# A change to a kernel

A Trainium2 kernel in raw Bass. Each change is traced through the code before it is run; then its result is given, and at the end why.

## The inputs

From the reference program:

~~~python
kernel_name = 'mk_flamingo_gated_d1_seqx_r4_2a2c68'
~~~

The reference program's inputs, by name, type and shape:

~~~text
x: float32 [4, 1024, 256]
ctx_1024: float32 [4, 77, 256]
g_xattn: float32 [1]
g_ffn: float32 [1]
L0_xattn_W_q: float32 [256, 256]
L0_xattn_b_q: float32 [256]
L0_xattn_W_k: float32 [256, 256]
L0_xattn_b_k: float32 [256]
L0_xattn_W_v: float32 [256, 256]
L0_xattn_b_v: float32 [256]
L0_xattn_W_o: float32 [256, 256]
L0_xattn_b_o: float32 [256]
L0_ffn_ln_g: float32 [256]
L0_ffn_ln_b: float32 [256]
L0_ffn_Wr: float32 [256, 7]
L0_ffn_W1: float32 [7, 256, 1024]
L0_ffn_W3: float32 [7, 256, 1024]
L0_ffn_W2: float32 [7, 1024, 256]
L0_ffn_W1s: float32 [256, 1024]
L0_ffn_W3s: float32 [256, 1024]
L0_ffn_W2s: float32 [1024, 256]
~~~

## The kernel

This version passes the check below. Parts that the changes do not touch are left out, as marked.

~~~python
from contextlib import ExitStack
import concourse.bass as bass
import concourse.mybir as mybir
F32 = mybir.dt.float32
F32R = mybir.dt.float32r
I32 = mybir.dt.int32
U32 = mybir.dt.uint32
ALU = mybir.AluOpType
ACT = mybir.ActivationFunctionType
AX = mybir.AxisListType
P = 128
B, S, D = 4, 1024, 256
SK = 77
H, DH = 16, 16
FF = 1024
# ... lines 16 to 19 left out
N = 512
TT = N // P
NB = T // N
KD = D // P
NF = FF // P
NPAIR = H // 2
NG = 2
SLOT = 2 * DH
# ... lines 28 to 32 left out
WCOLS = KD * FF
PIECE = 512
NPIECE = 3 * WCOLS // PIECE
# ... lines 36 to 47 left out
NSTEP0 = WCOLS // PIECE
MAX_HEADS = ((0, 6), (6, 12), (12, 16))
class Turn:
# ... lines 51 to 53 left out
    def at(self, n):
        return isinstance(self.n, int) and self.n == n
    def next(self):
# ... lines 57 to 66 stand in the diff
    do("context")
    do("weights", 1)
    do("project_keys")
    do("keep_busy", 2, 4, "ident_ready", 1)
    do("stats_x", b)
# ... lines 72 to 105 stand in the diff
    do("stack", n)
    do("maxima", n, 0)
# ... lines 108 to 115 stand in the diff
    do("norm2", b)
    do("transpose_z", b)
    do("maxima", n, 3)
    do("keep_busy", 2, 12, "m_done", TT + 3)
def second_period(do, b):
# ... lines 121 to 135 left out
    nxt("stats_x")
    nxt("keys")
    do("scores", b, 0)
    nxt("scale_x")
    nxt("residual")
# ... lines 141 to 320 left out
def token_blocks(eng, steps):
    def do(step, *args):
        if step in steps:
            steps[step](*args)
    start, end = Turn(0, 0), Turn(NB // 2 - 1, 1)
    first_period(do, start)
    second_period(do, start.next())
    with eng.Fori(1, NB // 2 - 1) as i:
        period(do, Turn(i, 0))
        period(do, Turn(i, 1))
    period(do, Turn(NB // 2 - 1, 0))
    last_period(do, end)
# ... lines 333 to 345 left out
def feature_at(h):
    p, w = h // 2, h % 2
    return h // 8 * P + column_tile(p, w) + place_in_tile(p) * DH
# ... lines 349 to 357 left out
    return 4 if b.at(NB - 2) or b.at(NB - 1) else 3
def place_bank(b, c):
# ... lines 360 to 366 stand in the diff
def maxT_bank(b):
    return 3
# ... lines 369 to 374 left out
class Steps:
    def __init__(self, eng, sem, base):
        self.eng, self.sem, self.base, self.k = eng, sem, base, 0
# ... lines 378 to 380 left out
    def wait(self):
        self.eng.wait_ge(self.sem, self.base + self.k)
def build(nc, a, out):
# ... lines 384 to 386 left out
    def sb(name, shape, dt=F32):
        return ctx.enter_context(nc.sbuf_tensor(name, shape, dt))
# ... lines 389 to 399 left out
    W0 = ar(0, 2, 3, WCOLS)
    W1_ = ar(48, 2, 3, WCOLS)
# ... lines 402 to 405 left out
    kst = ar(96, NPAIR, 2, SK)
    kbd = ar(101, KD, 8, SK)
    hTs = [ar(130, 2, KD, N), ar(106, 2, KD, N)]
    gT = ar(114, 2, RING, N)
    ctx_s = ar(114, 2, KD, B * SK)
    k_s = ar(119, 2, KD, B * SK)
# ... lines 412 to 415 left out
    def af(off_kb, *dims):
        n = 1
        for d in dims:
            n *= d
        v = AF[:, off_kb * KB:off_kb * KB + n]
        names = "abcd"[:len(dims)]
        if len(dims) == 1:
            return v
        return v.rearrange(f"p ({' '.join(names)}) -> p {' '.join(names)}", **dict(zip(names, dims)))
    xb = [af(0, TT, D), af(4, TT, D)]
    prob = [af(8, 2, N), af(12, 2, N), af(20, 2, N), sb("probabilities", [P, 2, N])]
    vst = af(16, H, SLOT)
    vall = af(24, B, D)
    x1 = [af(28, TT, D), af(32, TT, D)]
    zb = af(36, TT, D)
    att = zb.rearrange("p a b -> p (a b)").rearrange("p (k n) -> p k n", k=KD)
    sil = [af(40, N), af(42, N)]
    xn = af(44, TT, D)
    gf = sb("hidden", [P, 2, N])
    stage = [af(0, WCOLS), af(8, WCOLS)]
    xg = [af(16, NR, D), af(22, NR, D)]
    ye = af(28, NR, D)
    by_token = [gf[:, j].rearrange("p (c f) -> p c f", f=SLOT) for j in range(2)]
    rden = [sb("recip_den0", [P, N // SLOT]), sb("recip_den1", [P, N // SLOT])]
# ... lines 440 to 449 stand in the diff
    bvb = af(39, D)[0:SK]
    small = sb("small_inputs", [P, NSMALL])
# ... lines 452 to 456 left out
    passed = sb("all_set", [P, 1])
# ... lines 458 to 469 left out
    bank = [ctx.enter_context(nc.psum_tensor(f"bank{j}", [P, 512], F32)) for j in range(8)]
    kscr = nc.dram_tensor("k_scratch", (2, D, B * SK), F32).ap()
# ... lines 472 to 492 left out
        return ar(96 if b.at(NB - 1) else 64, TP, RT).rearrange("p (c t) r -> p c t r", t=g.nt)
    def one_hot_values(b, c):
        g = Group(b)
        return ar(100 if b.at(NB - 1) else 68, TP, 3, NSL).rearrange("p (c t) k s -> p c t k s", t=g.nt)
# ... lines 497 to 503 stand in the diff
    dve_s1 dve_s2 choose_step slot_step table_step r_onehots r_counts counts_read r_totals rexp_done gates_ready r_const
    oh_row oh_column gate_parts oh_val placed place_added tok_next
    gather_idx gathered0 gathered1 scattered ye_free
    xeT_ready xe_hi xe_f xe_lo sidx_ready gw_ready""".split()
    sig = {n: sem(n) for n in names}
    stage_loaded = [sig["stage_loaded0"], sig["stage_loaded1"]]
    shared_loaded = [sig[f"shared_loaded{j}"] for j in range(3)]
    x_loaded = [sig["x_loaded0"], sig["x_loaded1"]]
    out_stored = [sig["out_stored0"], sig["out_stored1"]]
    gathered = [sig["gathered0"], sig["gathered1"]]
    x_rows = a["x"].rearrange("b s d -> (b s) d").rearrange("(n t p) d -> n p t d", t=TT, p=P)
    z_rows = zscr.rearrange("(n t p) d -> n p t d", t=TT, p=P)
# ... lines 516 to 521 left out
    wsv = [a["L0_ffn_W1s"].rearrange("(k p) f -> p k f", p=P),
# ... lines 523 to 527 left out
        before = 16 if buf == 0 else 0
# ... lines 529 to 531 left out
    def apart(eng):
        eng.sem_inc(sig["passed"], 1)
    block = ctx.enter_context(nc.Block())
    @block.sync
    def _(sp):
        sp.sem_inc(out_stored[1], 16)
        def load_attention(j, end, loaded):
            sp.dma_start(watt_stage[:, j:end], a["att"][:, j:end]).then_inc(loaded, 16)
        sp.dma_start(ctx_f.rearrange("p k b t -> p (k b t)"), a["ctx"]).then_inc(sig["ctx_loaded"], 16)
        load_attention(1, 2, sig["wk_loaded"])
        sp.dma_start(xb[0], x_rows[0]).then_inc(x_loaded[0], 16)
        sp.dma_start(small[:, :], a["small"]).then_inc(sig["small_loaded"], 16)
        load_attention(0, 1, sig["wq_loaded"])
        load_attention(2, 4, stage_loaded[0])
# ... lines 546 to 574 stand in the diff
                if not b.at(0):
                    sp.wait_ge(sig["m_done"], b.n * TT)
                    kd = kscr.rearrange("s (g j d) (b t) -> s j d g b t", g=KD, j=8, b=B)
# ... lines 578 to 583 stand in the diff
                for base, part in ((0, 0), (32, 0), (64, 1)):
                    for w in range(2):
                        sp.dma_start(kst[base + 16 * w:base + 16 * w + 16, :, w, :].bitcast(F32), ks[part, w, :, :, bt, :])\
                          .then_inc(sig["kst_loaded"], 16)
        def stack_queries(b):
            sp.wait_ge(sig["qh_ready"], (b.n + 1) * KD)
            if b.at(1):
                sp.wait_ge(sig["scores_ready"], NPAIR)
            for r in range(4):
                for base in (0, 64):
                    sp.dma_start(qst[base:base + 32, r::4, :].bitcast(F32), q_of(b)[32 * r:32 * r + 32, 0].bitcast(F32)).then_inc(sig["qst_loaded"], 16)
            sp.wait_ge(sig["ql_ready"], (b.n + 1) * KD)
            for r in range(4):
                sp.dma_start(qst[32:64, r::4, :].bitcast(F32), q_of(b)[32 * r:32 * r + 32, 1].bitcast(F32)).then_inc(sig["qst_loaded"], 16)
        def stack_maxima(b):
            sp.wait_ge(sig["mtr_ready"], b.n + 1)
            for r0, r1, loaded in ((0, 2, sig["qst_loaded"]), (2, NPAIR, sig["qst_rest_loaded"])):
                sp.dma_start(qst[96:112, r0:r1, :].bitcast(F32),
                             mtr[:, :].bitcast(F32).unsqueeze(1).broadcast_to([H, r1 - r0, N])).then_inc(loaded, 16)
        def store_z(b):
            sp.wait_ge(sig["z_ready"], (b.n + 1) * TT)
            sp.dma_start(z_rows[b.n], zb).then_inc(sig["z_stored"], 16)
            if not (b.at(NB - 2) or b.at(NB - 1)):
                sp.dma_start(xb[b.c], x_rows[b.n + 2]).then_inc(x_loaded[b.c], 16)
        def store_out(b):
            if b.at(NB - 1):
                return
            sp.wait_ge(sig["acc_done"], (b.n + 1) * TT)
            sp.dma_start(out_rows[b.n], x1[b.c]).then_inc(out_stored[b.c], 16)
        def load_weights(e):
            for j in range(3):
                sp.wait_ge(sig["wsplit_lo"], (e.n * 3 + 3 + j) * NSTEP0)
                buf, _ = matrix(e, j)
                sp.dma_start(stage[buf].rearrange("p (k f) -> p k f", k=wv[j].shape[2]), wv[j][e.n])\
# ... lines 618 to 625 left out
        token_blocks(sp, {"bias_keys": first_keys, "keys": load_keys, "stack": stack_queries,
                          "stack_maxima": stack_maxima, "norm2": first_weights, "more_shared": more_shared,
                          "shared_out": store_out})
        with_experts(sp, expert)
        for c in range(2):
            sp.wait_ge(out_stored[c], 16 * NB // 2 + 16 * c)
        sp.wait_ge(sig["scattered"], 16 * NR * E)
    @block.gpsimd
    def _(pool):
        st = Steps(pool, sig["pool_const"], 0)
        def do(ins):
            st.did(ins)
            st.wait()
        pool.sem_inc(sig["ye_free"], 1)
        pool.sem_inc(sig["wsplit_lo"], 2)
# ... lines 641 to 645 left out
        pool.sem_inc(sig["placed"], 1)
        pool.sem_inc(sig["place_added"], 1)
# ... lines 648 to 654 stand in the diff
                              pattern=[[-1, H], [0, SK]], channel_multiplier=1))
        pool.memset(passed[:, :], 0.0).then_inc(sig["zeros_ready"], 1)
        do(pool.memset(nhalf[:, :], -0.5))
        do(pool.memset(mones[:, :], 1.0))
        do(pool.affine_select(out=lower[:, :], in_=mones[:, :], compare_op=ALU.is_gt, fill=0.0, base=0,
                              pattern=[[1, P]], channel_multiplier=-1))
        do(pool.memset(vst[0:SK], 1.0))
        pool.memset(passed[:, :], 0.0).then_inc(sig["ones_ready"], 1)
        def stats_x(b):
# ... lines 664 to 669 left out
        def residual(b):
# ... lines 671 to 674 left out
        def weights(first):
            if first < 2:
                return
            for j in range(2, 4):
                pool.wait_ge(sig["wsplit_hi"], j + 1)
                pool.tensor_tensor(wat[:, 1, j], watt_stage[:, j], wat[:, 0, j].bitcast(F32), ALU.subtract)\
                    .then_inc(sig["wsplit_lo"], 1)
            pool.wait_ge(sig["wr_hi"], 1)
            pool.tensor_tensor(wrs[:, :, E:2 * E], wrf, wrs[:, :, 0:E].bitcast(F32), ALU.subtract).then_inc(sig["wr_ready"], 1)
        def split_shared(first, last):
            for n in range(first, last):
                m, col, h = n // NSTEP0, n % NSTEP0 * PIECE, n // 2
# ... lines 687 to 694 stand in the diff
            for k in range(KD):
                pool.wait_ge(sig["ah_ready"], b.n * KD + k + 1)
# ... lines 697 to 699 left out
        def first_values():
            pool.wait_ge(sig["v_ready"], B)
            pool.tensor_copy(vst[0:SK, :, 0:DH], vall[0:SK, 0, :].rearrange("t (h d) -> t h d", d=DH))\
                .then_inc(sig["vst_ready"], 1)
        def stationary_values(b):
            if b.c == 0 and not b.at(0):
                pool.wait_ge(sig["pv_done"], b.n * NPAIR)
                pool.tensor_copy(vst[0:SK, :, 0:DH], vall[0:SK, b.i, :].rearrange("t (h d) -> t h d", d=DH))\
                    .then_inc(sig["vst_ready"], 1)
        def norm2(b):
# ... lines 710 to 712 left out
            pool.tensor_scalar(vs[1][:, :], mv[1][:, :, 1], 1.0 + EPS, EPS * EPS, ALU.mult, ALU.add)\
# ... lines 714 to 716 left out
        def route_const():
            pool.memset(r_cum[:, :, :, :], 0.0).then_inc(sig["r_const"], 1)
            pool.iota(r_col[:, :], pattern=[[1, NSL]], base=-8 * NR, channel_multiplier=0,
                      allow_small_or_imprecise_dtypes=True).then_inc(sig["r_const"], 1)
            pool.memset(r_tab[:, :, :, :], 0.0).then_inc(sig["r_const"], 1)
            pool.iota(r_em8[:, :], pattern=[[1, E]], base=-8, channel_multiplier=0,
                      allow_small_or_imprecise_dtypes=True).then_inc(sig["r_const"], 1)
            pool.iota(r_tok[:, :, :], pattern=[[0, 2], [P, TP]], base=1, channel_multiplier=1,
                      allow_small_or_imprecise_dtypes=True).then_inc(sig["r_const"], 1)
            pool.iota(r_iota[:, :], pattern=[[1, P]], base=0, channel_multiplier=0,
                      allow_small_or_imprecise_dtypes=True).then_inc(sig["r_const"], 1)
            pool.iota(r_steps[:, :], pattern=[[RT, NR - 1]], base=RT, channel_multiplier=0,
                      allow_small_or_imprecise_dtypes=True).then_inc(sig["r_const"], 1)
            pool.iota(r_slot[:, :], pattern=[[RT, NR]], base=0, channel_multiplier=1,
                      allow_small_or_imprecise_dtypes=True).then_inc(sig["r_const"], 1)
        def split_pieces(part):
            for n in range(part * 4, min(part * 4 + 4, POOL_PIECES)):
                m, j = n // 4, n % 4
                cols = slice(j * PIECE, (j + 1) * PIECE)
                pool.wait_ge(sig["wsplit_hi"], 4 * NSTEP0 + n + 1)
                pool.tensor_tensor(W1_[:, 1, m, cols], stage[matrix(Turn(0, 0), m)[0]][:, cols],
                                   W1_[:, 0, m, cols].bitcast(F32), ALU.subtract).then_inc(sig["wsplit_lo"], 1)
        def onehot_values(b, c):
# ... lines 740 to 742 left out
            wide = lambda v: v[:, cs, g.tiles].unsqueeze(3).broadcast_to([P, nc, g.nt, NSL])
# ... lines 744 to 749 left out
            pool.tensor_tensor(v[:, :, :, 0], v[:, :, :, 2].bitcast(F32), wide(r_tok), ALU.mult)\
                .then_inc(sig["oh_val"], 1)
            if c == 0:
                pool.wait_ge(sig["gates_ready"], g.n + 2)
                apart(pool)
                pool.tensor_scalar(r_gh[:, :, g.tiles], r_g[:, :, g.tiles], 1.0, None, ALU.mult).then_inc(sig["gate_parts"], 1)
# ... lines 756 to 758 left out
            pool.tensor_tensor(v[:, :, :, 1], v[:, :, :, 2].bitcast(F32), wide(r_gh.bitcast(F32)), ALU.mult)\
# ... lines 760 to 762 left out
            pool.tensor_tensor(v[:, :, :, 2], v[:, :, :, 2].bitcast(F32), wide(r_gl), ALU.mult)\
# ... lines 764 to 772 left out
                    .then_inc(gathered[e.c], 16)
        def first_gather():
# ... lines 775 to 781 stand in the diff
        for c in range(2):
            pool.wait_ge(out_stored[c], 16 * NB // 2 + 16 * c)
# ... lines 784 to 798 left out
    def _(act):
        def split_attention(j):
            act.copy(wat[:, 0, j], watt_stage[:, j]).then_inc(sig["wsplit_hi"], 1)
        def context():
            act.wait_ge(sig["ctx_loaded"], 16)
            act.copy(ctx_s[:, 0], ctx_f.rearrange("p k b t -> p k (b t)")).then_inc(sig["ctx_hi"], 1)
        def weights(first):
            if first == 1:
                act.wait_ge(sig["wk_loaded"], 16)
                split_attention(1)
            elif first == 0:
                act.wait_ge(sig["wq_loaded"], 16)
# ... lines 811 to 816 left out
        def bias_keys():
            act.wait_ge(sig["small_loaded"], 16)
            for k in range(KD):
                act.wait_ge(sig["kps_ready"], k + 1)
                act.activation(k_s[:, 0, k], bank[k][:, 0:B * SK], ACT.Identity, bias=bk[:, k:k + 1])\
                   .then_inc(sig["k_hi"], 1)
        def split_shared(h):
            act.wait_ge(shared_loaded[h % 3], 16 * (h // 3 + 1))
            for j in range(2):
# ... lines 826 to 837 stand in the diff
            for k in range(KD):
                act.wait_ge(sig["xT_ready"], b.n * KD + k + 1)
                act.copy(xT[:, 0, k], bank[6 + k][:, :]).then_inc(sig["xh_ready"], 1)
        def queries_out(b):
            for k in range(KD):
                act.wait_ge(sig["q_ready"], b.n * KD + k + 1)
                act.activation(q_of(b)[:, 0, k], bank[queries_bank(b) + k][:, :], ACT.Identity, bias=bq[:, k:k + 1])\
                   .then_inc(sig["qh_ready"], 1)
        def maxima_T(b):
            act.wait_ge(sig["mT_ready"], b.n + 1)
            if b.at(1):
                act.wait_ge(sig["qst_loaded"], 16 * NQST)
                act.wait_ge(sig["qst_rest_loaded"], 16)
            act.copy(mtr[:, :], bank[maxT_bank(b)][0:H, :]).then_inc(sig["mtr_ready"], 1)
# ... lines 852 to 857 stand in the diff
            for w in range(2):
                last = act.activation(prob[p % 4][0:SK, w], bank[2 * (p % 2) + w][0:SK, :], ACT.Exp, scale=DH ** -0.5)
            last.then_inc(sig["exp_done"], 1)
# ... lines 861 to 881 left out
        def hidden_hi(b, f):
            act.wait_ge(sig["gmul_done"], b.n * NF + f + 1)
            act.copy(gT[:, 0, f % RING], gf[:, f % 2]).then_inc(sig["gh_ready"], 1)
# ... lines 885 to 906 left out
        def first_pieces(part):
            if part == 2:
                act.wait_ge(sig["placed"], NB)
            for n in range(4 * part, 4 * part + 4):
# ... lines 911 to 918 left out
                act.wait_ge(sig["acc_done"], NB * TT)
                act.dma_start(out_rows[b.n], x1[b.c]).then_inc(out_stored[b.c], 16)
# ... lines 921 to 927 stand in the diff
                           "gate_exps": gate_exps, "first_pieces": first_pieces,
                           "first_tokens": first_tokens, "shared_out": store_last})
        def expert(e):
            base = NB * NF + e.n * 2 * NF
            for n in range(2 * NF + 1):
                if n >= 1:
                    act.wait_ge(sig["gmul_done"], base + n)
                    act.copy(gT[:, 0, (n - 1) % RING, 0:HALF], gf[:, (n - 1) % 2, 0:HALF]).then_inc(sig["gh_ready"], 1)
                if n < 2 * NF:
                    act.wait_ge(sig["a_ready"], base + n + 1)
                    act.activation(sil[n % 2][:, 0:HALF], bank[2 * (n % 2)][:, 0:HALF], ACT.Silu)\
                       .then_inc(sig["sil_done"], 1)
                if not e.at(E - 1) and n < NPIECE:
# ... lines 941 to 945 left out
    def _(dve):
        def context():
# ... lines 948 to 950 left out
        def weights(first):
            if first < 2:
                dve.wait_ge(sig["wsplit_hi"], 2 - first)
                dve.tensor_tensor(wat[:, 1, first], watt_stage[:, first], wat[:, 0, first].bitcast(F32), ALU.subtract)\
                   .then_inc(sig["wkq_lo"], 1)
        def bias_keys():
            for k in range(KD):
                dve.wait_ge(sig["k_hi"], k + 1)
# ... lines 959 to 964 stand in the diff
                dve.wait_ge(sig["vps_ready"], b // 2 * 2 + 2)
                dve.tensor_tensor(vall[0:SK, b], bank[6 + b // 2][0:SK, b % 2 * D:b % 2 * D + D], bvb[:, :], ALU.add)\
                   .then_inc(sig["v_ready"], 1)
        def norm_stats(st, which, src, ready):
# ... lines 969 to 972 left out
            for t in range(TT):
                last = dve.bn_aggr(mv[which][:, t], stt[which][:, t])
                if t < TT - 1:
                    st.did(last)
            last.then_inc(ready, 1)
        def stats_x(b):
# ... lines 979 to 983 left out
        def scale_x(b):
            if b.at(2):
                dve.wait_ge(sig["wsplit_lo"], 4 * NSTEP0)
# ... lines 987 to 989 left out
            for t in range(TT):
                dve.tensor_scalar(xn[:, t], xb[b.c][:, t], mv[0][:, t, 0:1], rstd[0][:, t:t + 1], ALU.subtract, ALU.mult)\
# ... lines 992 to 997 left out
        def queries_out(b):
            for k in range(KD):
                dve.wait_ge(sig["qh_ready"], b.n * KD + k + 1)
# ... lines 1001 to 1003 left out
        def maxima(b, t):
            dve.wait_ge(sig["m_ready"], b.n * TT + t + 1)
            for j, (h0, h1) in enumerate(MAX_HEADS):
                last = dve.tensor_reduce(mx[:, t, h0:h1],
                                         bank[max_banks(b, t)[j]][:, 0:(h1 - h0) * SK].rearrange("p (h t) -> p h t", t=SK), AX.X, ALU.max)
            last.then_inc(sig["m_done"], 1)
            if b.at(0) and t == 0:
                dve.wait_ge(sig["consts_loaded"], 32)
                dve.wait_ge(sig["tanh_done"], 2)
                dve.tensor_scalar(tbo[:, :], tbo[:, :], tgx[:, 0:1], None, ALU.mult).then_inc(sig["tbo_ready"], 1)
# ... lines 1014 to 1019 stand in the diff
                dve.wait_ge(sig["zT_ready"], KD)
            both = normed.rearrange("p (c f) -> p c f", f=SLOT)
            for g in range(2):
                dve.wait_ge(sig["pv_done"], b.n * NPAIR + 4 * half + 2 * g + 2)
                dve.transpose(gf[:, g], bank[pv_bank(b, 4 * half + 2 * g)][:, :]).then_inc(sig["pv_read"], 1)
                dve.wait_ge(sig["pv_read"], b.n * 4 + 2 * half + g + 1)
                st.did(dve.reciprocal(rden[g][:, :], by_token[g][:, :, DH]))
                st.wait()
                st.did(dve.tensor_tensor(both[:, :, g * DH:(g + 1) * DH], by_token[g][:, :, 0:DH],
                                         rden[g][:, :].unsqueeze(2).broadcast_to([P, N // SLOT, DH]), ALU.mult))
            st.wait()
            assert st.k == 4
            dve.transpose(att[:, half], normed[:, :]).then_inc(sig["attn_done"], 1)
# ... lines 1033 to 1039 stand in the diff
                dve.wait_ge(sig["oproj_ready"], b.n * TT + (t // 2 * 2 + 2 if b.at(0) else t + 1))
                dve.scalar_tensor_tensor(out=x1[b.c][:, t], in0=bank[project_bank(b, t)][:, project_at(b, t):project_at(b, t) + D],
                                         scalar=tgx[:, 0:1], in1=xb[b.c][:, t], op0=ALU.mult, op1=ALU.add)\
# ... lines 1043 to 1047 left out
        def norm2(b):
# ... lines 1049 to 1051 left out
            for t in range(TT):
                dve.tensor_scalar(zb[:, t], x1[b.c][:, t], mv[1][:, t, 0:1], rstd[1][:, t:t + 1], ALU.subtract, ALU.mult)\
                   .then_inc(sig["z_ready"], 1)
        def transpose_z(b):
            for k in range(KD):
                dve.wait_ge(sig["hl_ready"], b.n * KD + k)
                dve.wait_ge(sig["hh_ready"], b.n * KD + k + 1)
                dve.tensor_scalar(hf[:, :], bank[z_bank(b) + k][:, :], lng[:, k:k + 1], lnb[:, k:k + 1], ALU.mult, ALU.add)\
# ... lines 1060 to 1071 left out
        def hidden_lo(b, f):
            dve.wait_ge(sig["gh_ready"], b.n * NF + f + 1)
            dve.tensor_tensor(gT[:, 1, f % RING], gf[:, f % 2], gT[:, 0, f % RING].bitcast(F32), ALU.subtract)\
# ... lines 1075 to 1097 left out
            def do(ins):
                st.did(ins)
                st.wait()
# ... lines 1101 to 1127 left out
        def counted(b):
            g = Group(b)
            dve.wait_ge(sig["r_counts"], g.n + 1)
            dve.tensor_tensor(r_inc[:, :, g.tiles],
                              bank[count_bank(b)][:, 0:2 * g.nt * E].rearrange("p (c t e) -> p c t e", c=2, e=E),
                              r_oh[:, :, g.tiles], ALU.mult).then_inc(sig["counts_read"], 1)
        def positions(b):
            g = Group(b)
            st = Steps(dve, sig["slot_step"], g.n * NPOSITION)
            def do(ins):
                st.did(ins)
                st.wait()
# ... lines 1140 to 1159 left out
            dve.tensor_tensor(gate[:, 1], gate[:, 0], e2, ALU.mult).then_inc(sig["gates_ready"], 1)
# ... lines 1161 to 1181 left out
        def table():
            st = Steps(dve, sig["table_step"], 0)
            def do(ins):
                st.did(ins)
                st.wait()
            dve.wait_ge(sig["r_totals"], 1)
            do(dve.tensor_tensor(r_mask[0:RT], r_slot[0:RT].unsqueeze(1).broadcast_to([RT, E, NR]),
                                 bank[3][0:RT, 0:E].unsqueeze(2).broadcast_to([RT, E, NR]), ALU.is_ge))
            dve.wait_ge(sig["place_added"], NB + 1)
            second = r_mask[0:RT].rearrange("p e r -> p (e r)").unsqueeze(1).broadcast_to([RT, 3, NSL])
            do(dve.tensor_tensor(r_tab[0:RT, 1], r_tab[0:RT, 1], second, ALU.mult))
# ... lines 1193 to 1198 left out
            do(dve.tensor_scalar(r_tab[0:RT, 1, 1], r_tab[0:RT, 1, 0], 0.0, 2.0 * T, ALU.is_lt, ALU.mult))
            do(dve.tensor_tensor(tabs[0:RT, :], r_tab[0:RT, 1, 0], r_tab[0:RT, 1, 1], ALU.add))
        def xe_lo(e, g):
# ... lines 1202 to 1206 left out
            dve.tensor_scalar(hf[:, 0:HALF], ps[:, 0:HALF], lng[:, k:k + 1], lnb[:, k:k + 1], ALU.mult, ALU.add)\
# ... lines 1208 to 1214 left out
        def last_pieces(b, f):
            if b.at(NB - 1) and 1 <= f <= NPIECE - POOL_PIECES:
                n = POOL_PIECES + f - 1
                m, j = n // 4, n % 4
                cols = slice(j * PIECE, (j + 1) * PIECE)
                dve.wait_ge(sig["wsplit_lo"], 4 * NSTEP0 + n)
# ... lines 1221 to 1227 stand in the diff
                           "hidden": hidden_lo, "choose": choose, "counted": counted,
                           "positions": positions, "one_hots": one_hots, "place": place, "table": table, "first_tokens": first_tokens})
# ... lines 1230 to 1232 left out
        def split_piece(e, n):
            m, j = n // 4, n % 4
            buf, _ = matrix(e, m)
            dve.wait_ge(sig["wsplit_hi"], e.n * NPIECE + 4 * NSTEP0 + n + 1)
            w = W1_ if e.c == 0 else W0
            cols = slice(j * PIECE, (j + 1) * PIECE)
            dve.tensor_tensor(w[:, 1, m, cols], stage[buf][:, cols], w[:, 0, m, cols].bitcast(F32), ALU.subtract)\
               .then_inc(sig["wsplit_lo"], 1)
        def y_out(e, half):
# ... lines 1242 to 1246 left out
            for t in range(NR // 2):
                dve.wait_ge(sig["acc_ready"], T // P + (e.n * 2 + half) * (NR // 2) + t + 1)
                r = half * (NR // 2) + t
                dve.tensor_scalar(ye[0:RT, r, :], bank[4 + t][0:RT, 0:D], gw[e.c][0:RT, r:r + 1], None, ALU.mult)\
                   .then_inc(sig["acc_done"], 1)
        def expert(e):
            base = NB * NF + e.n * 2 * NF
# ... lines 1254 to 1258 left out
            for n in range(2 * NF + 1):
                if n >= 1:
                    dve.wait_ge(sig["gh_ready"], base + n)
                    dve.tensor_tensor(gT[:, 1, (n - 1) % RING, 0:HALF], gf[:, (n - 1) % 2, 0:HALF],
                                      gT[:, 0, (n - 1) % RING, 0:HALF].bitcast(F32), ALU.subtract)\
                       .then_inc(sig["gl_ready"], 1)
                if n < 2 * NF:
                    dve.wait_ge(sig["b_ready"], base + n + 1)
                    dve.wait_ge(sig["sil_done"], base + n + 1)
                    dve.wait_ge(sig["gl_ready"], base + max(n - 1, 0))
                    dve.tensor_tensor(gf[:, n % 2, 0:HALF], bank[2 * (n % 2) + 1][:, 0:HALF], sil[n % 2][:, 0:HALF],
                                      ALU.mult).then_inc(sig["gmul_done"], 1)
# ... lines 1271 to 1279 left out
    def _(pe):
# ... lines 1281 to 1284 left out
        def project_keys():
            pe.wait_ge(sig["ctx_lo"], 1)
            pe.wait_ge(sig["wkq_lo"], 1)
            for m in range(KD):
                for k in range(KD):
                    last = three(bank[m][:, 0:B * SK], [wat[:, j, 1, k, m * P:(m + 1) * P] for j in range(2)],
                                 [ctx_s[:, j, k] for j in range(2)], k == 0, k == KD - 1)
                last.then_inc(sig["kps_ready"], 1)
        def project_values():
            pe.wait_ge(sig["wsplit_lo"], NSTEP0 - 1)
            pe.wait_ge(sig["xl_ready"], KD)
            for b in range(B):
                for k in range(KD):
                    last = three(bank[6 + b // 2][0:SK, b % 2 * D:b % 2 * D + D],
                                 [ctx_s[:, j, k, b * SK:(b + 1) * SK] for j in range(2)],
                                 [wat[:, j, 2, k] for j in range(2)], k == 0, k == KD - 1)
                last.then_inc(sig["vps_ready"], 1)
# ... lines 1302 to 1305 left out
        def transpose_x(b):
            if b.at(0):
                pe.wait_ge(sig["ident_ready"], 1)
            if b.at(1):
                pe.wait_ge(sig["v_ready"], B)
            elif not b.at(0):
# ... lines 1312 to 1314 left out
            for k in range(KD):
# ... lines 1316 to 1319 left out
                mm.then_inc(sig["xT_ready"], 1)
        def queries(b):
# ... lines 1322 to 1324 left out
            elif not b.at(1):
# ... lines 1326 to 1330 left out
                mm.then_inc(sig["q_ready"], 1)
        def maxima(b, t):
# ... lines 1333 to 1341 stand in the diff
                if t == 0:
                    pe.wait_ge(sig["qh_ready"], 2 * KD)
                if t == 1:
                    pe.wait_ge(sig["pv_read"], 4)
            else:
                pe.wait_ge(sig["m_done"], b.n * TT + t)
                if t == 0:
# ... lines 1349 to 1355 stand in the diff
                        pe.wait_ge(sig["place_added"], b.n - 1)
            for j, (h0, h1) in enumerate(MAX_HEADS):
                for k in range(KD):
                    g0, g1 = max(h0, 8 * k), min(h1, 8 * k + 8)
                    if g0 < g1:
                        mm = pe.matmul(bank[max_banks(b, t)[j]][:, (g0 - h0) * SK:(g1 - h0) * SK], q_of(b)[:, 0, k, t * P:(t + 1) * P],
                                       kbd[:, k, g0 - 8 * k:g1 - 8 * k, :], start=True, stop=True)
            mm.then_inc(sig["m_ready"], 1)
        def maxima_T(b):
            pe.wait_ge(sig["m_done"], (b.n + 1) * TT)
            for t in range(TT):
                mm = pe.transpose(bank[maxT_bank(b)][0:H, t * P:(t + 1) * P], mx[:, t], ident[:, :])
            mm.then_inc(sig["mT_ready"], 1)
        def pv(b, p):
            if p == 0:
                if b.at(0):
                    pe.wait_ge(sig["ones_ready"], 1)
                pe.wait_ge(sig["vst_ready"], b.i + 1)
# ... lines 1374 to 1376 left out
            elif b.at(1):
                if p == 4:
                    pe.wait_ge(sig["lg_done"], 1)
            elif p == 4:
                pe.wait_ge(sig["acc_done"], (b.n - 1) * TT)
            pe.wait_ge(sig["exp_done"], b.n * NPAIR + p + 2)
            for q in (p, p + 1):
                for w in range(2):
                    at = column_tile(q, w)
                    mm = pe.matmul(bank[pv_bank(b, p)][at:at + SLOT, :], vst[0:SK, 2 * q + w, :], prob[q % 4][0:SK, w],
                                   start=True, stop=True)
            mm.then_inc(sig["pv_done"], 2)
        def pair_scores(b, p):
            for w in range(2):
                mm = pe.matmul(bank[2 * (p % 2) + w][0:SK, :], kst[0:112, p, w, :], qst[0:112, p, :], start=True, stop=True)
            mm.then_inc(sig["scores_ready"], 1)
        def first_scores(b):
            pe.wait_ge(sig["qst_loaded"], (b.n + 1) * 16 * NQST)
            if b.c == 0:
                pe.wait_ge(sig["kst_loaded"], (b.i + 1) * 96)
            if b.at(0):
                pe.wait_ge(sig["m_done"], TT)
# ... lines 1399 to 1404 left out
        def scores(b, half):
            if half == 0:
                pe.wait_ge(sig["qst_rest_loaded"], (b.n + 1) * 16)
# ... lines 1408 to 1419 left out
        def project(b):
            pe.wait_ge(sig["al_ready"], (b.n + 1) * KD)
            if b.at(0):
                pe.wait_ge(sig["wsplit_lo"], NSTEP0)
# ... lines 1424 to 1435 left out
        def transpose_z(b):
            if b.at(NB - 1):
                pe.wait_ge(sig["counts_read"], NPAIRS + 1)
            elif not b.at(0):
                pe.wait_ge(sig["m_done"], (b.n + 1) * TT + 1)
# ... lines 1441 to 1462 left out
        def up(b, f):
            if b.at(0) and f == 0:
                pe.wait_ge(sig["wsplit_lo"], 4 * NSTEP0)
# ... lines 1466 to 1530 left out
        def expert(e):
            base = NB * NF + e.n * 2 * NF
            w = W1_ if e.c == 0 else W0
            def down(n):
                half, f = n // NF, n % NF
                pe.wait_ge(sig["gl_ready"], base + n + 1)
# ... lines 1537 to 1543 left out
            pe.wait_ge(sig["wsplit_lo"], e.n * NPIECE + 4 * NSTEP0 + NPIECE)
            pe.wait_ge(sig["xe_lo"], e.n * 4 + 2)
            pe.wait_ge(sig["gmul_done"], base)
            pe.wait_ge(sig["gmul_done"], NB * NF)
            for n in range(2 * NF):
# ... lines 1549 to 1551 left out
                if n >= 2:
                    pe.wait_ge(sig["gmul_done"], base + n - 1)
# ... lines 1554 to 1596 left out
~~~

## The check

Each version is built for the chip and then run in the instruction-level simulator with its race detector on. The run must end, and the outputs must be finite and agree with the reference within bounds. A version can fail by a data race, a semaphore race, a deadlock, NaN or inf, wrong values, a read of memory that it has not written, or a refusal by the build. The simulator fills memory that was never written with NaN and refuses most reads of bytes that still belong to an earlier tile.

## Change 1, to the kernel above

~~~diff
--- before.py
+++ after.py
@@ -57,10 +57,6 @@
         return Turn(self.i, 1) if self.c == 0 else Turn(self.i + 1, 0)
     def prev(self):
         return Turn(self.i, 0) if self.c == 1 else Turn(self.i - 1, 1)
-def norm(do, b):
-    do("stats_x", b)
-    do("scale_x", b)
-    do("residual", b)
 def first_period(do, b):
     n = b.next()
     do("keep_busy", 2, 18, "ident_ready", 1)
@@ -72,34 +68,34 @@
     do("weights", 0)
     do("scale_x", b)
     do("bias_keys")
+    do("more_shared")
     do("transpose_x", b)
+    do("spread_keys")
     do("weights", 2)
     do("keep_busy", 2, 4, "ident_ready", 1)
     do("queries", b)
     do("keep_busy", 3, 4, "ident_ready", 1)
     do("queries_out", b)
     do("keys", b)
-    do("residual", b)
     do("stack", b)
-    do("shared_weights")
+    do("shared_hi", 0, 6)
+    do("shared_lo", 0, 6)
     for t in range(TT):
         do("maxima", b, t)
         if t == 1:
             do("keep_busy", 6, 4, "xl_ready", KD)
-        if t == 2:
-            do("project_values")
+    do("project_values")
     do("maxima_T", b)
     do("keep_busy", 4, 8, "m_done", TT)
     do("stack_maxima", b)
-    do("more_shared")
+    do("stats_x", n)
     do("values_out")
-    norm(do, n)
+    do("shared_lo", 6, NPIECE)
+    do("scale_x", n)
+    do("residual", b)
     do("first_scores", b)
     do("transpose_x", n)
-    do("route_const")
     do("scores", b, 0)
-    do("shared_hi", 3, 5)
-    do("shared_lo", 6, 10)
     do("queries", n)
     do("scores", b, 1)
     do("queries_out", n)
@@ -108,8 +104,8 @@
     do("maxima", n, 1)
     do("attention_hi", b)
     do("project", b)
-    do("shared_hi", 5, 6)
-    do("shared_lo", 10, NPIECE)
+    do("residual", n)
+    do("route_const")
     do("project_out", b)
     do("maxima", n, 2)
     do("keep_busy", 3, 18, "m_done", TT + 2)
@@ -360,7 +356,7 @@
     return 3 if c == 1 else 5
 def max_banks(b, t):
     if b.at(0):
-        return (0, 1, 2) if t % 2 else (3, 4, 5)
+        return (3, 4, 5) if t % 2 else (0, 1, 2)
     if b.at(1):
         return (3, 4, 5) if t % 2 else (0, 1, 2)
     return 3, 4, 5
@@ -440,10 +436,12 @@
     normed = sb("normed_heads", [P, N])
     hf = normed
     watt_stage = af(8, 4, 2 * D)
-    sh_stage = [af(kb, WCOLS // 2) for kb in (32, 40, 28, 32, 40, 44)]
+    sh_stage = [v.rearrange("p a n -> p (a n)") for v in (prob[2], prob[3], gf)] + \
+        [af(kb, WCOLS // 2) for kb in (32, 40, 28)]
     ctx_f = af(36, KD, B, SK)
     ident = sb("ident", [P, P])
     mones = sb("ones", [P, P])
+    own_head = sb("rows_of_head", [P, 8])
     lower = sb("earlier_tokens", [P, P])
     lgs = prob[3][0:2 * E, 0]
     tbo = af(19, D)
@@ -497,7 +495,7 @@
     names = """passed consts_loaded small_loaded ctx_loaded wk_loaded wq_loaded stage_loaded0 stage_loaded1 shared_loaded0 shared_loaded1 shared_loaded2 x_loaded0 x_loaded1 ident_ready zeros_ready ones_ready pool_const
     tanh_done wkq_lo wsplit_hi wsplit_lo tbo_ready ctx_hi ctx_lo wr_hi wr_ready kps_ready k_hi k_lo k_stored vps_ready v_ready
     mv_ready rstd_pre rstd_ready xn_ready xb_ready xT_ready xh_ready xl_ready q_ready qh_ready ql_ready
-    qst_loaded qst_rest_loaded kst_loaded kbd_loaded vst_ready m_ready m_done mT_ready mtr_ready
+    qst_loaded qst_rest_loaded kst_loaded kbd_spread heads_ready kbd_loaded vst_ready m_ready m_done mT_ready mtr_ready
     scores_ready exp_done pv_done pv_read norm_step attn_done ah_ready al_ready oproj_ready x1_ready mv2_ready rstd2_pre rstd2_ready
     z_ready z_stored zT_ready hh_ready hf_ready hl_ready lg_ready lgs_ready lgT_ready lg_low lg_done
     a_ready b_ready sil_done gmul_done gh_ready gl_ready acc_ready acc_done out_stored0 out_stored1
@@ -546,29 +544,19 @@
         sp.dma_start(bvb[:, :], a["L0_xattn_b_v"].partition_broadcast(SK)).then_inc(sig["consts_loaded"], 16)
         sp.dma_start(tbo[:, :], a["L0_xattn_b_o"].partition_broadcast(P)).then_inc(sig["consts_loaded"], 16)
         sp.dma_start(xb[1], x_rows[1]).then_inc(x_loaded[1], 16)
-        def load_shared(h):
-            if h >= 3:
-                sp.wait_ge(sig["wsplit_lo"], NSTEP0 + 2 * (h - 2))
-            if h == 5:
-                sp.wait_ge(sig["xT_ready"], 2 * KD)
-            m, part = h // 2, h % 2
-            kk = wsv[m].shape[1] // 2
-            sp.dma_start(sh_stage[h].rearrange("p (k f) -> p k f", k=kk), wsv[m][:, part * kk:(part + 1) * kk])\
-              .then_inc(shared_loaded[h % 3], 16)
-        for h in range(3):
-            load_shared(h)
+        def load_shared(first, last):
+            for h in range(first, last):
+                m, part = h // 2, h % 2
+                kk = wsv[m].shape[1] // 2
+                sp.dma_start(sh_stage[h].rearrange("p (k f) -> p k f", k=kk), wsv[m][:, part * kk:(part + 1) * kk])\
+                  .then_inc(shared_loaded[h % 3], 16)
+        load_shared(0, 3)
         def first_keys():
-            sp.wait_ge(sig["zeros_ready"], 1)
-            sp.wait_ge(sig["k_hi"], KD)
-            for j in range(8):
-                sp.dma_start(kbd[16 * j:16 * j + 16, :, j, :].bitcast(F32), k_s[16 * j:16 * j + 16, 0, :, 0:SK].bitcast(F32))\
-                  .then_inc(sig["kbd_loaded"], 16)
             sp.wait_ge(sig["k_lo"], KD)
             for j in range(2):
                 sp.dma_start(kscr[j].rearrange("(k p) t -> p k t", p=P), k_s[:, j].bitcast(F32)).then_inc(sig["k_stored"], 16)
         def more_shared():
-            for h in range(3, 6):
-                load_shared(h)
+            load_shared(3, 6)
         def load_keys(b):
             if b.c == 0:
                 bt = b.i
@@ -578,6 +566,8 @@
                     for j in range(8):
                         sp.dma_start(kbd[16 * j:16 * j + 16, :, j, :].bitcast(F32), kd[0, j, :, :, bt, :])\
                           .then_inc(sig["kbd_loaded"], 16)
+                if b.at(0):
+                    sp.wait_ge(sig["zeros_ready"], 1)
                 sp.wait_ge(sig["k_stored"], 32)
                 sp.wait_ge(sig["scores_ready"], b.n * NPAIR)
                 ks = kscr.rearrange("s (r w d) (b t) -> s w d r b t", w=2, d=DH, b=B)
@@ -648,7 +638,11 @@
         do(pool.memset(ident[:, :], 0.0))
         pool.affine_select(out=ident[:, :], in_=ident[:, :], compare_op=ALU.not_equal, fill=1.0, base=0,
                            pattern=[[-1, P]], channel_multiplier=1).then_inc(sig["ident_ready"], 1)
-        do(pool.memset(kbd.bitcast(F32), 0.0))
+        do(pool.memset(own_head[:, :], 1.0))
+        do(pool.affine_select(out=own_head[:, :], in_=own_head[:, :], compare_op=ALU.is_ge, fill=0.0, base=0,
+                              pattern=[[-DH, 8]], channel_multiplier=1))
+        pool.affine_select(out=own_head[:, :], in_=own_head[:, :], compare_op=ALU.is_ge, fill=0.0, base=DH - 1,
+                           pattern=[[DH, 8]], channel_multiplier=-1).then_inc(sig["heads_ready"], 1)
         kneg = kst[96:112].rearrange("p a b t -> p (a b) t")
         do(pool.memset(kst.bitcast(F32), 0.0))
         do(pool.affine_select(out=kneg, in_=kneg.bitcast(F32), compare_op=ALU.not_equal, fill=-1.0, base=0,
@@ -687,8 +681,6 @@
                 pool.wait_ge(sig["wsplit_hi"], NSTEP0 + n + 1)
                 pool.tensor_tensor(W0[:, 1, m, col:col + PIECE], sh_stage[h][:, n % 2 * PIECE:(n % 2 + 1) * PIECE],
                                    W0[:, 0, m, col:col + PIECE].bitcast(F32), ALU.subtract).then_inc(sig["wsplit_lo"], 1)
-        def shared_weights():
-            split_shared(0, 6)
         def attention_lo(b, half):
             if half == 0:
                 return
@@ -775,7 +767,7 @@
             pool.wait_ge(sig["z_stored"], 16 * NB)
             gather(Turn(0, 0))
             gather(Turn(0, 1))
-        token_blocks(pool, {"stats_x": stats_x, "residual": residual, "weights": weights, "shared_weights": shared_weights,
+        token_blocks(pool, {"stats_x": stats_x, "residual": residual, "weights": weights,
                             "shared_lo": split_shared, "values_out": first_values, "scores": attention_lo, "stack": stationary_values, "norm2": norm2,
                             "route_const": route_const, "first_pieces": split_pieces, "one_hots": onehot_values,
                             "table": first_gather})
@@ -826,12 +818,9 @@
                 m, col = h // 2, (h % 2 * 2 + j) * PIECE
                 act.copy(W0[:, 0, m, col:col + PIECE], sh_stage[h][:, j * PIECE:(j + 1) * PIECE])\
                    .then_inc(sig["wsplit_hi"], 1)
-        def shared_weights():
+        def shared_hi(first, last):
             act.activation(tgx[:, :], gx, ACT.Tanh).then_inc(sig["tanh_done"], 1)
             act.activation(tgf[:, :], gy, ACT.Tanh).then_inc(sig["tanh_done"], 1)
-            for h in range(3):
-                split_shared(h)
-        def shared_hi(first, last):
             for h in range(first, last):
                 split_shared(h)
         def transpose_x(b):
@@ -852,6 +841,8 @@
         def exps(b, p):
             if b.at(0) and p == 0:
                 act.wait_ge(sig["wsplit_lo"], NSTEP0)
+            if b.at(0) and (p == 2 or p == 3):
+                act.wait_ge(sig["wsplit_lo"], NSTEP0 + 2 * (p - 1))
             act.wait_ge(sig["scores_ready"], b.n * NPAIR + p + 1)
             if p >= 4:
                 act.wait_ge(sig["pv_done"], b.n * NPAIR + (p - 4) // 2 * 2 + 2)
@@ -921,7 +912,7 @@
         def first_tokens(half):
             for g in range(2 * half, 2 * half + 2):
                 xe_hi(Turn(0, 0), g)
-        token_blocks(act, {"context": context, "weights": weights, "bias_keys": bias_keys, "shared_weights": shared_weights, "shared_hi": shared_hi,
+        token_blocks(act, {"context": context, "weights": weights, "bias_keys": bias_keys, "shared_hi": shared_hi,
                            "hidden": hidden_hi, "first_scores": first_scores, "scores": scores, "attention_hi": attention_hi,
                            "transpose_x": transpose_x, "queries_out": queries_out, "maxima_T": maxima_T,
                            "transpose_z": transpose_z, "logits": logits, "up": up, "last_hidden": last_hidden,
@@ -959,6 +950,12 @@
                 dve.scalar_tensor_tensor(out=k_s[:, 1, k], in0=bank[k][:, 0:B * SK], scalar=bk[:, k:k + 1],
                                          in1=k_s[:, 0, k].bitcast(F32), op0=ALU.add, op1=ALU.subtract)\
                    .then_inc(sig["k_lo"], 1)
+        def spread_keys():
+            dve.wait_ge(sig["heads_ready"], 1)
+            dve.wait_ge(sig["k_hi"], KD)
+            dve.tensor_tensor(kbd, k_s[:, 0, :, 0:SK].bitcast(F32).unsqueeze(2).broadcast_to([P, KD, 8, SK]),
+                              own_head[:, :].unsqueeze(1).unsqueeze(3).broadcast_to([P, KD, 8, SK]), ALU.mult)\
+               .then_inc(sig["kbd_spread"], 1)
         def values_out():
             dve.wait_ge(sig["consts_loaded"], 32)
             for b in range(B):
@@ -1014,6 +1011,8 @@
         def scores(b, half):
             st = Steps(dve, sig["norm_step"], (b.n * NG + half) * 4)
             dve.wait_ge(sig["z_stored"], b.n * 16)
+            if b.at(0):
+                dve.wait_ge(sig["wsplit_lo"], NSTEP0 + 6)
             if b.at(1):
                 dve.wait_ge(sig["hl_ready"], KD)
                 dve.wait_ge(sig["gl_ready"], 2)
@@ -1033,7 +1032,7 @@
         def project_out(b):
             st = Steps(dve, sig["dve_s2"], b.n * 7)
             if b.at(0):
-                dve.wait_ge(sig["wsplit_lo"], NSTEP0 + 6)
+                dve.wait_ge(sig["wsplit_lo"], 4 * NSTEP0)
             dve.wait_ge(sig["xb_ready"], (b.n + 1) * TT)
             dve.wait_ge(out_stored[b.c], b.i * 16 + 16 * b.c)
             for t in range(TT):
@@ -1221,7 +1220,7 @@
                 dve.wait_ge(sig["wsplit_hi"], 4 * NSTEP0 + n + 1)
                 dve.tensor_tensor(W1_[:, 1, m, cols], stage[matrix(Turn(0, 0), m)[0]][:, cols],
                                   W1_[:, 0, m, cols].bitcast(F32), ALU.subtract).then_inc(sig["wsplit_lo"], 1)
-        token_blocks(dve, {"context": context, "weights": weights, "bias_keys": bias_keys, "values_out": values_out,
+        token_blocks(dve, {"context": context, "weights": weights, "bias_keys": bias_keys, "values_out": values_out, "spread_keys": spread_keys,
                            "stats_x": stats_x, "scale_x": scale_x, "scores": scores, "transpose_x": transpose_x,
                            "project_out": project_out, "queries_out": queries_out, "norm2": norm2, "transpose_z": transpose_z, "logits_T": logits_T,
                            "maxima": maxima, "up": up, "last_hidden": last_hidden, "shared_out": shared_out,
@@ -1333,9 +1332,11 @@
             if b.at(0):
                 if t == 0:
                     pe.wait_ge(sig["k_lo"], KD)
+                    pe.wait_ge(sig["qh_ready"], KD)
+                    pe.wait_ge(sig["kbd_spread"], 1)
+                elif t == 1:
                     pe.wait_ge(sig["ql_ready"], KD)
-                    pe.wait_ge(sig["kbd_loaded"], 128)
-                elif t >= 2:
+                else:
                     pe.wait_ge(sig["m_done"], t - 1)
             elif b.at(1):
                 pe.wait_ge(sig["m_done"], TT + max(t - 1, 0))
@@ -1349,7 +1350,7 @@
                     pe.wait_ge(sig["x1_ready"], b.n * TT)
                     pe.wait_ge(sig["ql_ready"], (b.n + 1) * KD)
                     if b.c == 0:
-                        pe.wait_ge(sig["kbd_loaded"], (b.i + 1) * 128)
+                        pe.wait_ge(sig["kbd_loaded"], b.i * 128)
                 if t == 1:
                     pe.wait_ge(sig["lg_done"], b.n)
                     if b.c == 1:
~~~

### Trace

1. The hunks, in order.
 - `norm` goes and the first period is reordered: `more_shared`, `spread_keys`, `shared_hi 0,6`, `shared_lo 0,6` and `6,NPIECE`, `residual`, `route_const` and `project_values` move.
 - `max_banks(0, t)` swaps its bank triples.
 - `sh_stage` becomes `prob[2]`, `prob[3]`, `gf`, then AF 32, 40, 28; `own_head` is new.
 - New semaphores are `kbd_spread` and `heads_ready`.
 - `load_shared` loses its waits, and `first_keys` loses its zeros wait and its kbd DMAs.
 - `load_keys` gains `zeros_ready`.
 - Pool builds `own_head` instead of zeroing kbd, and DVE gains `spread_keys`.
 - ACT merges the tanhs into `shared_hi`, and `exps` gets waits for p = 2, 3.
 - DVE `scores` and `project_out` change thresholds, and PE `maxima` changes its waits.

2. kbd: who writes its zeros now? `spread_keys` writes the whole of `kbd`, [128, 2, 8, 77], as key × `own_head`. The mask is 1 where p − 16j ≥ 0 and 15 − p + 16j ≥ 0. Partition 0 keeps column 0, partition 37 column 2, partition 127 column 7. Pool's three steps are separated by `do`, and the last increments `heads_ready`, for which DVE waits. `k_hi` ≥ 2 covers both halves of the key. Both inputs are in SBUF from partition 0, with three free dims each, which the three-3-D layout holds. PE waits for `kbd_spread` before t = 0. Complete and ordered.

3. Does the kbd count still match? Block 0 no longer adds 128 to `kbd_loaded`. Block 2 (i = 1) loads eight DMAs, 128, and PE waits `b.i * 128` = 128. Block 4 waits 256 after two rounds. The constants agree. `kst` is still protected from Pool's fills: `load_keys(0)` waits `zeros_ready`, which follows them.

4. Banks of the first maxima. t = 0 now writes banks 0-2; banks 0 and 1 were read by `bias_keys`, and PE waits `k_lo` ≥ 2, which follows both the ACT and the DVE read. t = 1 writes 3-5; the block-0 queries sit in banks 4 and 5, and `ql_ready` ≥ 2 closes their readers. t = 2 waits `m_done` ≥ 1 for banks 0-2, and t = 3 waits 2. `maxima_T` in bank 3 waits `m_done` ≥ 4. These close.

5. Stage reuse. WCOLS = 2·1024 = 2048, so a half is 1024 floats, 4 KiB, and NSTEP0 = 4. `wsplit_lo` starts at 2 and gains 2 from the attention pieces, so piece n brings it to 5 + n. Pieces 0 and 1 read `prob[2]`: `exps(0, 2)` waits 4 + 2 = 6. Pieces 2 and 3 read `prob[3]`: p = 3 waits 8. Pieces 4 and 5 read `gf`: DVE `scores` waits 10 before its transpose. AF 28 is `x1[0]`, and `project_out` waits 16, all twelve pieces. AF 40 is `sil`; PE `up` waits 16 before `a_ready` can let ACT write it. Each low piece follows its high piece through `wsplit_hi`. AF 32 is `x1[1]`, written in a later `project_out`. No overwrite is found.

6. Can the new order stop? ACT's `shared_hi(0, 6)` needs loads 3 to 5, which SP issues after `first_keys`, needing only `k_lo`. Pool's first six low pieces follow ACT's high pieces. `values_out` needs `project_values`, which follows the four maxima; those need only DVE, K and Q. `tanh_done` reaches 2 at the start of `shared_hi`, called once. `tbo_ready` then serves `residual`, whose body is left out. No cycle appears in the printed lines.

7. Now the waits deleted from `load_shared`. Three semaphores serve six loads: `.then_inc(shared_loaded[h % 3], 16)`. ACT waits `act.wait_ge(shared_loaded[h % 3], 16 * (h // 3 + 1))`: for h = 0, `shared_loaded0` ≥ 16; for h = 3, ≥ 32. Loads 0-2 now have buffers distinct from loads 3-5, so the bytes need no wait. Does the semaphore need one?

8. Before, load 3 waited `wsplit_lo` ≥ 4 + 2 = 6. That meant Pool's pieces 0 and 1 were done, hence ACT's copies, hence ACT had already passed `shared_loaded0` ≥ 16. The deleted line thus kept load 3's increments away from the wait for load 0. After the change SP issues loads 0-2, runs `first_keys`, which waits only `k_lo` ≥ 2, starts two stores to `kscr` and issues loads 3-5.

9. Does `k_lo` imply that load 0 landed? `k_lo` comes from DVE after `kps_ready`, which depends on `ctx_loaded`, `wk_loaded` and `small_loaded`. None is an increment of `shared_loaded0`, and no printed SP line waits on a shared semaphore. ACT reaches its first shared wait in `shared_hi`, after `queries_out`, so its place proves nothing to SP either.

10. Does sharing the SP queue order them? The Trainium skill's DMA page says completion is not FIFO per issuing engine, that a DMA's 16 increments come from engines finishing independently, and that two DMAs in flight on one semaphore let a wait for the first pass through the second's increments. Concretely, load 0 may have posted 10 while load 3 posts 6: the count is 16 and ACT reads `prob[2]` before its last bytes land. Pairs 1/4 and 2/5 have the same shape. For h = 3 the wait of 32 needs both totals, so only the first three waits are ambiguous. Elsewhere in the printed code loads on a reused semaphore either are waited for as a total (`qst_loaded`, `kst_loaded`) or are issued after the earlier wait was met (`x_loaded`).

11. Remaining places. Pool's `residual(n)` and `route_const` come after `attention_lo`; the bodies that decide `residual`'s waits are left out. `transpose_x(1)` waits `v_ready` ≥ 4 before banks 6 and 7, and `values_out` still precedes it. `own_head` is 32 bytes a partition. Nothing further is raised.

12. Weighing: data, banks and counts close. The open place is `shared_loaded0..2`, where increments of loads 3-5 can meet the ≥ 16 waits meant for loads 0-2 because the `wsplit_lo` wait in `load_shared` is gone. That lack of order exists on every schedule, even if the early loads usually land in time. The forecast is a report on the semaphore; the remaining doubt is whether the detector credits one queue's DMAs with an order.

Verdict before the run: it fails with a semaphore race (chance of passing: 27 in 100).

### Result

The version failed with a semaphore race.

~~~text
SemaphoreRace: Activation (I-1103) waits for semaphore $108 shared_loaded0 >= 16, which can be met by SP (I-62) (incremented it to 16) and also by SP (I-68) (incremented it to 32): on hardware the wait may pass after either.
~~~

## Trying a fix

Steps 7 to 10 already found this fault. SP (I-62) fits load 0 and SP (I-68) load 3, both on `shared_loaded0`, and Activation (I-1103) is the `>= 16` wait for `h` = 0. The repair makes SP see load `h - 3` complete before it issues load `h`.

~~~diff
--- before.py
+++ after.py
@@ -547,4 +547,6 @@
         def load_shared(first, last):
             for h in range(first, last):
+                if h >= 3:
+                    sp.wait_ge(shared_loaded[h % 3], 16)
                 m, part = h // 2, h % 2
                 kk = wsv[m].shape[1] // 2
~~~

Each later load is now issued after all 16 increments of the earlier load on its semaphore, so ACT's wait for 16 can only be met by that earlier load. All three pairs are covered. The new waits depend only on loads SP has already issued, so they add no cycle, and the early placement of `more_shared` stays. No semaphore or byte is added. The remaining risk is a second fault in left-out bodies such as `residual`. Chance of passing: 77 in 100.

The patched version passed the check.

The run confirms that the semaphore race is gone and that no other fault shows in the check; the patched version was not run on a chip. The patch cures the fault for all three pairs, though no run tested one pair alone. It gives up the overlap of loads 3 to 5 with the load each is paired with, and SP's later steps stand behind those waits. The printed code shows no other place to mend.

## Why change 1 failed

For a wait for at least a count, an increment that it did not count is safe when it is ordered after the wait, or after the increments that the wait counted. The message states the rule's other side, and the Trainium skill's DMA page gives it for two DMAs in flight on one semaphore.

Before the change, the deleted `wsplit_lo` wait supplied the first order. The patch supplies the second. A chip running the failing version could copy stale bytes of `prob[2]` into `W0`; not run.

The trace in hindsight. The forecast was right. Steps 7 to 10 decided it. Step 12's remaining doubt is answered by the failing run: the detector credits the increments of two DMAs in flight from one issuing engine with no such order.

In step 10, "Pairs 1/4 and 2/5 have the same shape" is supported by the code, though the message names just `shared_loaded0`. Recounted: WCOLS 2048, NSTEP0 4, `wsplit_lo` 5 + n after piece n, and thresholds 6, 8, 10 and 16 agree. Step 9 is false in one detail: `kps_ready` does not depend on `small_loaded`, since `project_keys` waits only `ctx_lo` and `wkq_lo`; `small_loaded` reaches `k_lo` through ACT's `k_hi`. The conclusion of step 9 stands, since none of these increments `shared_loaded0`.

Step 6 left `residual`'s body unseen and step 11 rested `residual(n)` on left-out lines. The patched version passes with the bank swap, `spread_keys`, the buffer reuse and the order of steps unchanged, which settles those doubts for the simulator's check.

To carry over. When a change deletes a wait ahead of a DMA because its buffer is now separate, check whether that wait also kept the DMA's increments from meeting an earlier load's wait on the same semaphore.
